# A change to a kernel

A Trainium2 kernel in raw Bass. Each change is traced through the code before it is run; then its result is given, and at the end why.

## The inputs

From the reference program:

~~~python
kernel_name = 'mk_perceiver_d1_seqx_r8_60ffd0'
~~~

The reference program's inputs, by name, type and shape:

~~~text
x: float32 [1, 128, 512]
ctx_4096: float32 [1, 2048, 512]
L0_xattn_Wq: float32 [1536, 512]
L0_xattn_Wk: float32 [384, 512]
L0_xattn_Wv: float32 [384, 512]
L0_xattn_Wo: float32 [512, 1536]
L0_attn_W_in: float32 [2048, 512]
L0_attn_conv_w: float32 [1024, 4]
L0_attn_conv_b: float32 [1024]
L0_attn_Wx: float32 [64, 1024]
L0_attn_dt_ln_w: float32 [32]
L0_attn_b_ln_w: float32 [16]
L0_attn_c_ln_w: float32 [16]
L0_attn_Wdt: float32 [1024, 32]
L0_attn_dt_bias: float32 [1024]
L0_attn_A: float32 [1024, 16]
L0_attn_D_param: float32 [1024]
L0_attn_W_out: float32 [512, 1024]
L0_ffn_gate_w: int32 [512, 1792]
L0_ffn_gate_z: int32 [4, 1792]
L0_ffn_gate_s: float32 [4, 1792]
L0_ffn_up_w: int32 [512, 1792]
L0_ffn_up_z: int32 [4, 1792]
L0_ffn_up_s: float32 [4, 1792]
L0_ffn_down_w: int32 [1792, 512]
L0_ffn_down_z: int32 [14, 512]
L0_ffn_down_s: float32 [14, 512]
~~~

## The kernel

This version passes the check below. Parts that the changes do not touch are left out, as marked.

~~~python
from contextlib import ExitStack
import concourse.bass as bass
from concourse import mybir
F32 = mybir.dt.float32
F32R = mybir.dt.float32r
I32 = mybir.dt.int32
ALU = mybir.AluOpType
ACT = mybir.ActivationFunctionType
AX_X = mybir.AxisListType.X
P = 128
T = 128
D = 512
KD = D // P
CTX = 2048
S = CTX + T
KV, G, HD = 4, 4, 96
HK = HD + 1
VW = HD + 2
CH = 256
NCH = 1 + CTX // CH
KT = S // P
NT = KV * KT
LAG = 4
NP = LAG + 1
DI = 1024
DT = DI // P
N = 16
R = 32
TAPS = 4
I = 1792
IT = I // P
GI = 4
ZC = 448
LATE = 14
SPLIT = 12
FIRST = 8
QUIET = 30
CONV = ((0,), (1,), (2, 3), (4, 5), (6, 7))
SOFT = ((0, 1), (1, 4), (4, 8))
NQ = 3 * N // 4
EARLY = 3
DT_B_C = ((0, R), (R, R + N), (R + N, R + 2 * N))
SCALE = float(HD) ** -0.5
LN_EPS = 1e-5
RMS_EPS = 1e-6
def chunk_cols(j):
    return (CTX, CTX + T) if j == 0 else ((j - 1) * CH, j * CH)
def build(nc, A, out):
    with ExitStack() as ctx:
        count = [0]
        def sem(name):
            return ctx.enter_context(nc.semaphore(name))
        def pair(name):
            return ctx.enter_context(nc.psum_tensor(name, [P, 1024], F32))
        def at(offset, name, shape, dt=F32):
            with ExitStack() as hold:
                if offset:
                    count[0] += 1
                    hold.enter_context(nc.sbuf_tensor(f"skip{count[0]}", [P, offset // 4], F32))
                return hold.enter_context(nc.sbuf_tensor(name, shape, dt))
        class Row:
            def __init__(self, start):
                self.at = start
            def put(self, name, shape, dt=F32):
                n = 4
                for s in shape[1:]:
                    n *= s
                t = at(self.at, name, shape, dt)
                self.at += (n + 31) // 32 * 32
                return t
# ... lines 71 to 91 left out
        KH = keys.put("KH", [HK, KV, S], F32R)
        kl_at = keys.at
        KL = keys.put("KL", [HK, KV, S], F32R)
        vh_at = keys.at
        VH = keys.put("VH", [P, KV, KT, VW], F32R)
        vl_at = keys.at
        VL = keys.put("VL", [P, KV, KT, VW], F32R)
        q_at = keys.at
        QH = keys.put("QH", [HK, KV, G * T], F32R)
        QL = keys.put("QL", [HK, KV, G * T], F32R)
        r_at = keys.at
        proj = Row(r_at)
        WKH, WKL, WVH, WVL = [proj.put(n, [P, KD, KV * HD], F32R) for n in ("WKH", "WKL", "WVH", "WVL")]
        HH = [proj.put(f"HH{i}", [P, KD, CH], F32R) for i in range(2)]
        HL = [proj.put(f"HL{i}", [P, KD, CH], F32R) for i in range(2)]
# ... lines 107 to 110 left out
        PH = [att.put(f"PH{i}", [P, G * T], F32R) for i in range(NP)]
        PL = [att.put(f"PL{i}", [P, G * T], F32R) for i in range(NP)]
        WO = [att.put(f"WO{i}", [HD, G, D]) for i in range(2)]
# ... lines 114 to 118 left out
        ZB = D * 4
# ... lines 120 to 177 left out
        HALF = G * T // 2
# ... lines 179 to 194 left out
        def add_aux(item):
            aux_items.append(item)
# ... lines 197 to 229 left out
        def aux_of(item):
            i = aux_index[item]
            return i % 2, i // 2
        def aux_banks(item):
            return (banks[1], banks[3]) if item == ("pr", KV - 1, 1) else aux[aux_of(item)[0]]
        def projected(h):
            pair, k = aux_of(("pr", h, 1))
            return aux_filled[pair], k + 1
        def w_row(kind, g):
            if g == KD - 1:
                return (w_gate3 if kind == "gate" else w_up3)[:, :]
            return (w_gate if kind == "gate" else w_up)[:, g, :]
        def piece(kind, g, c):
            if kind == "down":
                return w_dn[:, g, :] if g < IT - 1 else w_dnx[:, 0, :]
            return w_row(kind, g)[:, c * ZC:(c + 1) * ZC]
# ... lines 246 to 249 left out
        slots = []
        for h, turn in ((-1, (0, 1)), (0, (0, 1, 2)), (1, (0, 1, 2, 3)), (2, (1, 2, 3))):
            slots += [turn[i % len(turn)] for i in range(owner[:by_pool].count(h))]
        slots += [1, 2] + [4, 6, 7, 5] + list(range(8, 16))
        def rows_landed(u):
            return q[f"zs_in{slots[u]}"], 32 * slots[:u + 1].count(slots[u])
        def before_in_slot(u):
            return max((v for v in range(u) if slots[v] == slots[u]), default=None)
        def weights_landed(u):
            kind, g, _ = units[u]
            if kind == "down":
                return q["wdn_in"], 16 * (owner[u] + 1 if g < IT - 1 else KV + 1)
            return q["wgate_in" if kind == "gate" else "wup_in"], 16 * (1 + (g + 1) % KD)
        def zeros_at(u):
            return homes[slots[u]][:, 0, :]
        def scales_at(u):
            return homes[slots[u]][:, 1, :].bitcast(F32)
        def down_high(i):
            return w_dnH[i][:]
        def down_low(i):
            return w_dnL[:, i, :]
        def scaled_by_dve(u):
            return u >= by_pool and units[u][0] == "down"
        def scaled(u):
            n = sum(scaled_by_dve(i) for i in range(u + 1))
            return (q["deq_dve"], n) if scaled_by_dve(u) else (q["deq_pool"], u + 1 - n)
        def low_part(s):
            return q["pl_ok"], s + 1
        def u_bank(i):
            return banks[(0, 1, 6, 6, 7, 7, 0, 5)[i]]
        def bcast(k):
            return ((B_b if k < 4 else C_b)[:, 4 * (k % 4):4 * (k % 4) + 4, :],
                    banks[(0, 1, 4, 5)[k % 4]][:, :].rearrange("p (i t) -> p i t", i=4))
        def z_of(k):
            bank, col = ((5, 0), (6, T), (7, 0))[k]
            return banks[bank][:, col:col + (SOFT[k][1] - SOFT[k][0]) * T].rearrange("p (i t) -> p i t", t=T)
        def parts_before(i):
            return i + (i > 0)
        def states(i, part):
            if i < 2 or part == 0:
                return slice(part * N // 2, (part + 1) * N // 2)
            return slice(N // 2, NQ) if part == 1 else slice(NQ, N)
        def scans_before(i):
            return 2 * i + max(0, i - 2)
        def decay(i, part):
            if i == 0:
                return dA0[:, states(i, part), :]
            if part == 2:
                return dA0[:, N // 2 + 4 * (i % 2):N // 2 + 4 * (i % 2) + 4, :]
            n = states(i, part)
            return pairs[2 * part][:, 0:(n.stop - n.start) * T].rearrange("p (n t) -> p n t", t=T)
        def du_turned(k):
            return banks[(5, 3)[k]][:, 0:(2 * k + 2) * T].rearrange("p (i t) -> p i t", t=T)
        def gate_tiles(half):
            return slice(EARLY, DT // 2) if half == 0 else slice(DT // 2, DT)
        def gate_bank(half):
            n = gate_tiles(half)
            return banks[2 + half][:, (n.start - 4 * half) * T:(n.stop - 4 * half) * T].rearrange("p (i t) -> p i t", t=T)
# ... lines 308 to 310 left out
            def load(dst, src, s):
                sp_q.dma_start(dst, src).then_inc(q[s], 16)
# ... lines 313 to 339 left out
            def load_unit():
                nonlocal unit
                former = before_in_slot(unit)
                if former is not None:
                    sp_q.wait_ge(*scaled(former))
                kind, g, c = units[unit]
                n = D if kind == "down" else ZC
                for dst, src in ((zeros_at(unit), A[kind + "_z"]), (scales_at(unit), A[kind + "_s"])):
                    load(dst[:, 0:n], src[g:g + 1, c * n:(c + 1) * n].to_broadcast([P, n]), f"zs_in{slots[unit]}")
                unit += 1
# ... lines 350 to 423 left out
            def dequantise(u):
                kind, g, c = units[u]
                pool.wait_ge(*weights_landed(u))
                pool.wait_ge(*rows_landed(u))
                w = piece(kind, g, c)
                n = D if kind == "down" else ZC
                pool.tensor_tensor(w.bitcast(I32), w.bitcast(I32), zeros_at(u)[:, 0:n],
                                   ALU.subtract).then_inc(q["deq_int"], 1)
                pool.wait_ge(q["deq_int"], u + 1)
                pool.tensor_copy(w, w.bitcast(I32)).then_inc(q["deq_cast"], 1)
                pool.wait_ge(q["deq_cast"], u + 1)
                pool.tensor_tensor(w, w, scales_at(u)[:, 0:n], ALU.mult).then_inc(q["deq_pool"], 1)
# ... lines 436 to 448 left out
            def last_states(i, n):
                pool.tensor_tensor(dBu[i % 3][:, n, :], dBu[i % 3][:, n, :], C_b[:, n, :],
                                   ALU.mult).then_inc(q["yc_pool"], 1)
# ... lines 452 to 464 left out
        def _(act):
            def rstd(src, dst, e, scale=1.0):
                act.activation(dst, src, ACT.Ln, bias=e, scale=scale).then_inc(q["act_seq"], 1)
                seq[0] += 1
                act.wait_ge(q["act_seq"], seq[0])
                return act.activation(dst, dst, ACT.Exp, scale=-0.5)
            seq = [0]
            def chain(ins):
                ins.then_inc(q["act_seq"], 1)
                seq[0] += 1
                act.wait_ge(q["act_seq"], seq[0])
            def take_nT(k):
                act.wait_ge(q["nT_filled"], 2 * k)
                act.activation(x_T[:, 0:KD // 2, :], banks[4][:, 0:2 * T].rearrange("p (k t) -> p k t", k=2),
                               ACT.Copy).then_inc(q["nT_act"], 1)
# ... lines 480 to 483 left out
            def evac_aux(item):
# ... lines 485 to 487 left out
                if item[0] == "xT":
# ... lines 489 to 491 left out
                    act.sem_inc(aux_free[pair], 1)
                elif item[0] == "q":
                    for dst, v in query_moves(QH, src, item[1]):
                        last = act.activation(dst, v, ACT.Copy)
                    last.then_inc(q["q_high"], 1)
                elif item[0] == "nm":
                    act.activation(QH[HD:HK, item[1], :], src[HD:HK, :], ACT.Copy).then_inc(aux_free[pair], 1)
            evac_aux(("xT",))
# ... lines 500 to 523 left out
            for s in range(NT + LAG):
# ... lines 525 to 533 left out
                if s >= LAG and (s - LAG) % KT == KT - 1:
# ... lines 535 to 541 left out
                    if hd == KV - 2:
                        act.dma_start(w_inu[:], A["w_in"][:, :, 0:DI]).then_inc(q["winu_in"], 16)
                    elif hd == KV - 1:
                        for dst, src, done in ((w_x[:], A["w_x"], "wx_in"),
                                               (w_dt[0:R, :], A["w_dt"], "wx_in"), (w_dt[R:R + 1, :], A["dt_bias"], "wx_in"),
# ... lines 547 to 574 left out
            def gate_tanh(half):
                act.wait_ge(q["g_filled"], half + 2)
                act.activation(g_s[:, gate_tiles(half), :], gate_bank(half), ACT.Tanh, scale=0.5).then_inc(q["gs_ok"], 1)
# ... lines 578 to 582 left out
            def softplus_tail(k):
                sl = slice(*SOFT[k])
                act.wait_ge(q["delta_filled"], k + 1)
                chain(act.activation(sig[:, sl, :], z_of(k), ACT.Abs))
                chain(act.activation(sig[:, sl, :], sig[:, sl, :], ACT.Exp, scale=-1.0))
                act.activation(sig[:, sl, :], sig[:, sl, :], ACT.Ln, bias=1.0).then_inc(q["dl_a"], 1)
            def take_bcast(k):
                act.wait_ge(q["bb_filled"], k + 1)
                dst, src = bcast(k)
                act.activation(dst, src, ACT.Copy).then_inc(q["bb_act"], 1)
            softplus_tail(0)
            def decays(i, part):
                if i >= 2:
                    act.wait_ge(q["scan_ok"], scans_before(i - 1) + min(part, 1) + 1)
                n = states(i, part)
                for m in range(n.start, n.stop):
                    last = act.activation(decay(i, part)[:, m - n.start, 1:T], delta[:, i, 1:T], ACT.Exp,
                                          scale=a_par[:, i, m:m + 1])
                last.then_inc(q["dA_ok"], 1)
            def take_turned(k):
                act.wait_ge(q["dT_filled"], k + 1)
                act.activation(du_T[:, (0, 2)[k]:(2, 6)[k], :], du_turned(k), ACT.Copy).then_inc(q["dT_ok"], 1)
# ... lines 605 to 646 left out
            def weight_high(i):
                act.wait_ge(q["deq_dve"], i + 1)
                act.activation(down_high(i), w_dn[:, i, :], ACT.Copy).then_inc(q["wd_high"], 1)
# ... lines 650 to 666 left out
        def _(dve):
            seq = [0]
            def chain(ins):
                ins.then_inc(q["dve_seq"], 1)
                seq[0] += 1
                dve.wait_ge(q["dve_seq"], seq[0])
            def norm_rows(k):
                x = x_res[:, :] if k < 2 else banks[2][:, :]
                chain(dve.bn_stats(stats[:, 0:6], x))
                dve.bn_aggr(stats[:, 6:8], stats[:, 0:6]).then_inc(q["stat_ok"], 1)
                dve.wait_ge(q["stat_ok"], k + 1)
                dve.wait_ge(q["rstd_ok"], k + 1)
                for half in range(2):
                    c = slice(half * D // 2, (half + 1) * D // 2)
                    dve.tensor_scalar(x_n[:, c], x[:, c], stats[:, 6:7], norm[:, 0:1],
                                      ALU.subtract, ALU.mult).then_inc(q["xn_ok"], 1)
            def take_nT(k):
                dve.wait_ge(q["nT_filled"], 2 * k)
                dve.tensor_copy(x_T[:, KD // 2:, :], banks[5][:, 0:2 * T].rearrange("p (k t) -> p k t",
                                                                                    k=2)).then_inc(q["nT_dve"], 1)
# ... lines 687 to 690 left out
            def wk_low(half):
                k = slice(KD // 2 * half, KD // 2 * (half + 1))
                dve.wait_ge(q["wk_high"], half + 1)
                dve.tensor_tensor(WKL[:, k, :], w_raw[0][:, k, :], WKH[:, k, :].bitcast(F32),
                                  ALU.subtract).then_inc(q["wk_split"], 1)
# ... lines 696 to 706 left out
            def take_aux(item):
# ... lines 708 to 711 left out
                if item[0] == "sm":
                    dve.reciprocal(r_sum[:], a[:, 0:G]).then_inc(aux_free[pair], 1)
                    dve.wait_ge(aux_free[pair], k + 1)
                elif item[0] == "sum":
                    g = slice(G // 2 * item[1], G // 2 * (item[1] + 1))
                    dve.reciprocal(r_sum[:, g], a[:, g]).then_inc(aux_free[pair], 1)
                    dve.wait_ge(aux_free[pair], k + 1)
                elif item[0] == "pr":
                    for m, bk in enumerate((a, b)):
                        if item[1] == KV - 1 and m == 0:
                            dve.wait_ge(q["tail_ok"], item[2] + 1)
                        elif item[1] == KV - 1:
                            dve.wait_ge(aux_filled[pair], k + 1)
                        dve.scalar_tensor_tensor(x_res[:], bk[:, :], r_sum[:, 2 * item[2] + m:2 * item[2] + m + 1],
                                                 x_res[:], ALU.mult, ALU.add).then_inc(q["x_acc"], 1)
                        dve.wait_ge(q["x_acc"], G * item[1] + 2 * item[2] + m + 1)
                    dve.sem_inc(aux_free[pair], 1)
                elif item[0] == "q":
                    h = item[1]
                    dve.wait_ge(q["q_high"], h + 1)
                    for (dst, v), (high, _) in zip(query_moves(QL, a, h), query_moves(QH, a, h)):
                        last = dve.tensor_tensor(dst, v, high.bitcast(F32), ALU.subtract)
                    last.then_inc(aux_free[pair], 1)
                elif item[0] == "mx":
                    _, h, j = item
                    lo, hi = chunk_cols(j)
# ... lines 738 to 748 left out
            def take_bcast(k):
                dve.wait_ge(q["bb_filled"], k + 1)
                dst, src = bcast(k)
                dve.tensor_copy(dst, src).then_inc(q["bb_dve"], 1)
            def zero_unit():
                nonlocal unit
                kind, g, c = units[unit]
                dve.wait_ge(*weights_landed(unit))
                dve.wait_ge(*rows_landed(unit))
                w = piece(kind, g, c)
                n = D if kind == "down" else ZC
                dve.tensor_tensor(w, w.bitcast(I32), zeros_at(unit)[:, 0:n], ALU.subtract).then_inc(q["deq_sub"], 1)
                if scaled_by_dve(unit):
                    dve.wait_ge(q["deq_sub"], unit + 1 - by_pool)
                    dve.tensor_tensor(w, w, scales_at(unit)[:, 0:n], ALU.mult).then_inc(q["deq_dve"], 1)
                unit += 1
# ... lines 765 to 834 left out
            def softplus(k):
                sl = slice(*SOFT[k])
                dve.wait_ge(q["dl_a"], k + 1)
                dve.scalar_tensor_tensor(delta[:, sl, :], z_of(k), 0.0, sig[:, sl, :],
                                         ALU.max, ALU.add).then_inc(q["delta_ok"], 1)
                dve.wait_ge(q["delta_ok"], k + 1)
                dve.tensor_tensor(du[:, sl, :], delta[:, sl, :], u_c[:, sl, :], ALU.mult).then_inc(q["du_ok"], 1)
            def grow(i, half, b=None):
                n = slice(half * N // 2, (half + 1) * N // 2)
                b = B_b[:, n, :] if b is None else b[:, :].rearrange("p (n t) -> p n t", t=T)
                dve.tensor_tensor(dBu[i][:, n, :], b, du[:, i:i + 1, :].to_broadcast([P, N // 2, T]),
                                  ALU.mult).then_inc(q["dBu_dve"], 1)
# ... lines 847 to 852 left out
            def gate_out(i):
                dve.wait_ge(q["y_filled"], i + 1)
                if i >= 2:
                    dve.wait_ge(q["y2_used"], i - 1)
                y = banks[6 + i % 2][:, 0:T]
                if i < EARLY:
                    last = dve.tensor_tensor(y2[i % 2][:], y, g_first[:, i, :], ALU.mult)
                else:
                    last = dve.scalar_tensor_tensor(y2[i % 2][:], y, 0.5, g_s[:, i, :], ALU.mult, ALU.mult)
                last.then_inc(q["y2_ok"], 1)
            def gate_product(half):
                dve.wait_ge(q["gs_ok"], half + 2)
                n = gate_tiles(half)
                dve.scalar_tensor_tensor(g_s[:, n, :], g_s[:, n, :], 1.0, gate_bank(half), ALU.add,
                                         ALU.mult).then_inc(q["gm_ok"], 1)
            def scan(i, part):
                flat = dBu[i % 3][:, states(i, part), :].rearrange("p n t -> p (n t)")
                dve.wait_ge(q["dA_ok"], scans_before(i) + part + 1)
                if part == 2:
                    dve.wait_ge(q["dBu_pe"], i - 1)
                dve.tensor_tensor_scan(flat, decay(i, part).rearrange("p n t -> p (n t)"),
                                       flat if part < 2 else banks[5][:, :], 0.0, ALU.mult, ALU.add).then_inc(q["scan_ok"], 1)
            def times_c(i, lo, hi, scans):
                n = slice(lo, hi)
                dve.wait_ge(q["scan_ok"], scans_before(i) + scans)
                dve.tensor_tensor(dBu[i % 3][:, n, :], dBu[i % 3][:, n, :], C_b[:, n, :], ALU.mult).then_inc(q["yc_ok"], 1)
# ... lines 879 to 924 left out
            def weight_low(i):
                dve.wait_ge(q["wd_high"], i + 1)
                dve.tensor_tensor(down_low(i), w_dn[:, i, :], down_high(i).bitcast(F32),
                                  ALU.subtract).then_inc(q["wd_low"], 1)
# ... lines 929 to 954 left out
        def _(pe):
            def mm3(dst, wh, wl, xh, xl, start, stop):
                pe.matmul(dst, wh, xh, start=start, stop=False)
                pe.matmul(dst, wh, xl, start=False, stop=False)
                return pe.matmul(dst, wl, xh, start=False, stop=stop)
            def hold_clock(n):
                for _ in range(n):
                    pe.matmul(banks[0][:, 0:P], ident[:], ident[:], start=True, stop=True)
            def start_aux(item):
# ... lines 964 to 967 left out
                if item[0] == "xT":
                    pe.wait_ge(q["consts"], 1)
                    for k4 in range(KD):
                        pe.wait_ge(q["xn_ok"], 1 + k4 // 2)
                        last = pe.transpose(a[:, k4 * T:(k4 + 1) * T], x_n[:, k4 * P:(k4 + 1) * P], ident[:])
                elif item[0] == "q":
                    h = item[1]
                    pe.wait_ge(q["xT_copy"], 1)
                    pe.wait_ge(q[f"wq_in{h % 2}"], 16 * (h // 2 + 1))
                    for m in range(G * HD // P):
                        for k4 in range(KD):
                            last = pe.matmul(a[:, m * T:(m + 1) * T], w_raw[h % 2][:, k4, m * P:(m + 1) * P],
                                             x_nT[:, k4, :], start=(k4 == 0), stop=(k4 == KD - 1))
                elif item[0] == "mx":
                    _, h, j = item
                    lo, hi = chunk_cols(j)
# ... lines 984 to 986 left out
                    for g in range(G):
                        bk = (a, b)[g // 2]
                        w = hi - lo
                        last = pe.matmul(bk[:, (g % 2) * w:(g % 2 + 1) * w], QH[0:HD, h, g * T:(g + 1) * T],
                                         KH[0:HD, h, lo:hi], start=True, stop=True)
                elif item[0] == "nm":
                    h = item[1]
                    pe.wait_ge(q["max_ok"], h + 1)
                    pe.wait_ge(q["ident_ok"], 1)
                    for g in range(G):
                        c = G * h + g
                        last = pe.matmul(a[0:HK, g * T:(g + 1) * T], neg_max[:, c:c + HK], ident_r[:],
                                         start=True, stop=True)
                elif item[0] == "sm":
                    h = item[1]
                    pe.wait_ge(q["o_raw_ok"], h + 1)
                    for g in range(G):
                        last = pe.transpose(a[:, g:g + 1], o_raw[HD:HK, g * T:(g + 1) * T], one[HD:HK, :])
                elif item[0] == "sum":
                    pe.wait_ge(*((q["o_rest"], 1) if item[1] else (q["o_raw_ok"], KV)))
                    for g in range(G // 2 * item[1], G // 2 * (item[1] + 1)):
                        last = pe.transpose(a[:, g:g + 1], o_raw[HD:HK, g * T:(g + 1) * T], one[HD:HK, :])
                elif item[0] == "pr":
                    _, h, half = item
                    if half == 0:
# ... lines 1012 to 1024 left out
            start_aux(("xT",))
            n = 0
            for j in range(NCH):
                lo, hi = chunk_cols(j)
                w = hi - lo
                hh, hl = HH[j % 2], HL[j % 2]
                if j == 0:
                    pe.wait_ge(q["xT_copy"], 1)
                    pe.wait_ge(q["wk_in"], 16)
                else:
                    pe.wait_ge(*((q["first_low"], 1) if j == 1 else (q["ctx_split"], 2 * j - 2)))
                for part in range(kv_parts(j)):
                    if n >= 4:
                        pe.wait_ge(q["kv_free"], n - 3)
                    dst = banks[n % 4]
                    if part < 2:
                        for m in range(2 - part):
                            c = slice((2 * part + m) * P, (2 * part + m + 1) * P)
                            for k4 in range(KD):
                                if j == 0:
                                    last = pe.matmul(dst[:, m * w:(m + 1) * w], w_raw[0][:, k4, c], x_nT[:, k4, :],
                                                     start=(k4 == 0), stop=(k4 == KD - 1))
                                    continue
                                if j == 1:
                                    pe.wait_ge(q["wk_split"], 1 + k4 // 2)
                                last = mm3(dst[:, m * w:(m + 1) * w], WKH[:, k4, c], WKL[:, k4, c],
                                           hh[:, k4, 0:w], hl[:, k4, 0:w], k4 == 0, k4 == KD - 1)
                    elif j == 0:
                        pe.wait_ge(q["wv_in"], 16)
                        for k4 in range(KD):
                            last = pe.matmul(dst[:, 0:KV * HD], x_nT[:, k4, :], w_raw[1][:, k4, :],
                                             start=(k4 == 0), stop=(k4 == KD - 1))
                    else:
                        if j == 1:
                            pe.wait_ge(q["wv_split"], 1)
                        c = slice((part - 2) * P, (part - 1) * P)
                        for k4 in range(KD):
                            last = mm3(dst[:, 0:KV * HD], hh[:, k4, c], hl[:, k4, c],
                                       WVH[:, k4, :], WVL[:, k4, :], k4 == 0, k4 == KD - 1)
                    last.then_inc(q["kv_filled"], 1)
                    n += 1
                    for item in mid.get((j, part), []):
                        start_aux(item)
                for item in pre[j]:
                    start_aux(item)
            pe.wait_ge(q["kv_free"], n)
            pe.wait_ge(q["pads"], 2 * KV + 3)
            for s in range(NT + LAG):
                h, t = s // KT, s % KT
                if s < NT:
                    if t == 0:
                        pair, k = aux_of(("nm", h))
                        pe.wait_ge(aux_free[pair], k + 1)
                    if s >= 3:
                        pe.wait_ge(*low_part(s - 3))
                    kc = slice(t * P, (t + 1) * P)
                    mm3(scores[s % 3][:, :], KH[:, h, kc], KL[:, h, kc], QH[:, h, :], QL[:, h, :],
                        True, True).then_inc(q["s_filled"], 1)
                for item in step_extra[s]:
                    start_aux(item)
                v = s - LAG
                if 0 <= v < NT:
                    hd, t = v // KT, v % KT
                    pe.wait_ge(*low_part(v))
                    if t == 0 and hd >= 1:
                        pe.wait_ge(q["o_raw_ok"], hd)
                    if v >= NT - 2:
                        last = mm3(banks[2][0:HK, 0:HALF], VH[:, hd, t, 0:HK], VL[:, hd, t, 0:HK],
                                   PH[v % NP][:, 0:HALF], PL[v % NP][:, 0:HALF], False, t == KT - 1)
                        if t == KT - 1:
                            last.then_inc(q["half_done"], 1)
                            for u in (t - 1, t):
                                last = mm3(rest[0:HK, 0:HALF], VH[:, hd, u, 0:HK], VL[:, hd, u, 0:HK],
                                           PH[(v - t + u) % NP][:, HALF:], PL[(v - t + u) % NP][:, HALF:], u < t, u == t)
                            last.then_inc(q["rest_done"], 1)
                            pe.wait_ge(q["rest_done"], 1)
                            pe.sem_inc(q["head_done"], 1)
                        continue
                    last = mm3(banks[2][0:HK, :], VH[:, hd, t, 0:HK], VL[:, hd, t, 0:HK],
                               PH[v % NP][:], PL[v % NP][:], t == 0, t == KT - 1)
                    last.then_inc(q["pv_ok"], 1)
                    if t == KT - 1:
                        pe.wait_ge(q["pv_ok"], v + 1)
                        pe.sem_inc(q["head_done"], 1)
            for half in range(2):
                start_aux(("sum", half))
                start_aux(("pr", KV - 1, half))
            hold_clock(13)
            def transposes(k, fillers=0):
                for k4 in range(KD):
                    if k4 == KD // 2:
                        hold_clock(fillers)
                    pe.wait_ge(q["xn_ok"], 2 * k + 1 + k4 // 2)
                    last = pe.transpose(banks[4 + k4 // 2][:, k4 % 2 * T:(k4 % 2 + 1) * T],
                                        x_n[:, k4 * P:(k4 + 1) * P], ident[:])
                    if k4 % 2 == 1:
                        last.then_inc(q["nT_filled"], 1)
            def half_ready(k, k4):
                pe.wait_ge(q[("nT_act", "nT_dve")[k4 // 2]], k)
            transposes(1, 2)
            hold_clock(2)
            pe.wait_ge(q["winu_in"], 16)
            for i in range(DT):
                if i == 6:
                    pe.wait_ge(q["conv_ok"], 1)
                for k4 in range(KD):
                    if i == 0:
                        half_ready(1, k4)
                    last = pe.matmul(u_bank(i)[:, (i % 2) * T:(i % 2 + 1) * T], w_inu[:, k4, i * P:(i + 1) * P],
                                     x_T[:, k4, :], start=(k4 == 0), stop=(k4 == KD - 1))
                if any(i == piece[-1] for piece in CONV):
                    last.then_inc(q["u_filled"], 1)
            pe.wait_ge(q["wing_in"], 16)
            def gate_tile(i):
                if i == EARLY:
                    pe.wait_ge(q["gs_ok"], 1)
                w = (w_ing0 if i < 4 else w_ing1[i // 2 - 2])[:, :, (i if i < 4 else i % 2) * P:(i % (4 if i < 4 else 2) + 1) * P]
                for k4 in range(KD):
                    last = pe.matmul(banks[2 + i // 4][:, (i % 4) * T:(i % 4 + 1) * T], w[:, k4, :],
                                     x_T[:, k4, :], start=(k4 == 0), stop=(k4 == KD - 1))
                if i == EARLY - 1 or i % 4 == 3:
                    last.then_inc(q["g_filled"], 1)
            def x_product(p):
                pe.wait_ge(q["u_ok"], p + 1)
                for m in CONV[p]:
                    last = pe.matmul(banks[4][:, 0:R + 2 * N], u_c[:, m, :], w_x[:, m, :],
                                     start=(m == 0), stop=(m == DT - 1))
                if p == len(CONV) - 1:
                    last.then_inc(q["ssm_filled"], 1)
            gate_tile(0)
            pe.wait_ge(q["wx_in"], 48)
            x_product(0)
            gate_tile(1)
            x_product(1)
            gate_tile(2)
            for p in range(2, len(CONV)):
                x_product(p)
            gate_tile(3)
            pe.wait_ge(q["wing_late"], 32)
            gate_tile(4)
            pe.wait_ge(q["spn_ok"], 1)
            pe.transpose(banks[5][0:R, 0:T], sp[:, 0:R], ident[:]).then_inc(q["tr_filled"], 1)
            def broadcast(k, cells=range(4)):
                if k >= 4:
                    pe.wait_ge(*((q["bb_dve"], 1) if k == 4 else (q["bb_act"], k - 4)))
                for m in cells:
                    n = R + 4 * k + m
                    dst = banks[(0, 1, 4, 5)[k % 4]][:, m * T:(m + 1) * T]
                    last = pe.matmul(dst, sp[:, n:n + 1].to_broadcast([P, P]), ident[:], start=True, stop=True)
                if cells[-1] == 3:
                    last.then_inc(q["bb_filled"], 1)
            def delta_products(k):
                for i in range(*SOFT[k]):
                    last = pe.matmul(z_of(k)[:, i - SOFT[k][0], :], w_dt[:, i * P:(i + 1) * P],
                                     dt_t[:], start=True, stop=True)
                last.then_inc(q["delta_filled"], 1)
            pe.wait_ge(q["spn_ok"], 3)
            broadcast(0, range(2))
            pe.wait_ge(q["dt_ok"], 1)
            pe.wait_ge(q["dt_one"], 1)
            delta_products(0)
            broadcast(0, range(2, 4))
            broadcast(1)
            broadcast(2)
            pe.wait_ge(q["delta_ok"], 1)
            broadcast(3)
            delta_products(1)
            delta_products(2)
            for k in (4, 6):
                gate_tile(k + 1 if k == 4 else k)
                if k == 6:
                    gate_tile(k + 1)
                broadcast(k)
                broadcast(k + 1)
            def mamba_out(i):
                pe.wait_ge(q["y2_ok"], i + 1)
                if i == 0:
                    pe.wait_ge(q["gm_ok"], 1)
                    pe.wait_ge(q["wout_in"], 48)
                    pe.matmul(banks[2][:, :], ident[:], x_res[:], start=True, stop=False)
                last = pe.matmul(banks[2][:, :], y2[i % 2][:], w_out[i // 3][:, i % 3, :], start=False, stop=(i == DT - 1))
                last.then_inc(q["y2_used"], 1)
            def turn(k):
                pe.wait_ge(q["du_ok"], 2 + k)
                pe.wait_ge(*((q["gm_ok"], 2) if k else (q["scan_ok"], scans_before(2))))
                for m in range(2 * k + 2):
                    last = pe.transpose(du_turned(k)[:, m, :], du[:, 2 + 2 * k + m, :], ident[:])
                last.then_inc(q["dT_filled"], 1)
            def outer_quarter(i):
                pe.wait_ge(q["dT_ok"], 1 if i < 4 else 2)
                pe.wait_ge(q["scan_ok"], scans_before(i))
                pe.matmul(banks[5][:, :], du_T[:, i - 2, :], b_diag[:, :, :].rearrange("p n t -> p (n t)"),
                          start=True, stop=True).then_inc(q["dBu_pe"], 1)
            pe.wait_ge(q["diag_ok"], 1)
            pe.wait_ge(q["bd_ok"], 1)
            for i in range(DT):
                if 2 <= i < DT - 1:
                    outer_quarter(i + 1)
                if i < 2:
                    pe.wait_ge(q["delta_ok"], 2 + i)
                elif i < DT - 1:
                    for k in range(0 if i == 2 else i - 1, i):
                        mamba_out(k)
                else:
                    pe.wait_ge(q["y2_ok"], i - 1)
                pe.matmul(banks[6 + i % 2][:, 0:T], d_diag[:, i, :], u_c[:, i, :], start=True, stop=False)
                if 1 <= i <= 2:
                    turn(i - 1)
                if i == 1:
                    outer_quarter(2)
                pe.wait_ge(q["yc_ok"], parts_before(i) + 1)
                for m in range(N):
                    if i == 0 and m == N // 2:
                        pe.wait_ge(q["yc_ok"], 2)
                    if i < DT - 2 and m == NQ or i == DT - 2 and m == N // 2:
                        pe.wait_ge(q["yc_pool"], i + 1)
                    elif i == DT - 1 and m >= N // 2 and m % 4 == 0:
                        pe.wait_ge(q["yc_ok"], parts_before(i) + m // 4)
                    last = pe.matmul(banks[6 + i % 2][:, 0:T], ident[:], dBu[i % 3][:, m, :],
                                     start=False, stop=(m == N - 1))
                last.then_inc(q["y_filled"], 1)
            mamba_out(DT - 2)
            mamba_out(DT - 1)
            def down(m):
                for i in range(GI * m, min(GI * m + GI, IT)):
                    first, last = i == 0, i == IT - 1
                    if i < SPLIT:
                        pe.wait_ge(q["wd_low"], i + 1)
                        pe.wait_ge(q["h_low"], m + 1)
                        mm3(banks[5][:, :], h_H[:, i, :], h_L[:, i, :], down_high(i), down_low(i), first, False)
                        continue
                    pe.wait_ge(*scaled(units.index(("down", i, 0))))
                    pe.wait_ge(q["h_part"], m + 1)
                    w = w_dn[:, i, :] if i < IT - 1 else w_dnx[:, 0, :]
                    mm = pe.matmul(banks[5][:, :], h_T[:, i, :], w, start=first, stop=last)
                if m == ffn_groups() - 1:
                    mm.then_inc(q["down_filled"], 1)
            hold_clock(12)
            transposes(2)
            for m in range(ffn_groups()):
                if m == 1:
                    pe.wait_ge(q["x_new"], 1)
                if m >= 2:
                    pe.wait_ge(q["h_part"], m - 1)
                for side, kind in enumerate(("gate", "up")):
                    pe.wait_ge(*scaled(units.index((kind, KD - 2, (min(GI * m + GI, IT) * P - 1) // ZC))))
                    for c in range(min(GI, IT - GI * m)):
                        i = GI * m + c
                        for k4 in range(KD):
                            if m == side == c == 0:
                                half_ready(2, k4)
                            last = pe.matmul(banks[2 * (m % 2) + side][:, c * T:(c + 1) * T],
                                             w_row(kind, k4)[:, i * P:(i + 1) * P], x_T[:, k4, :],
                                             start=(k4 == 0), stop=(k4 == KD - 1))
                    last.then_inc(q[kind + "_filled"], 1)
                if m >= 2:
                    down(m - 2)
            for m in range(ffn_groups() - 2, ffn_groups()):
                down(m)
def ffn_groups():
    return (IT + GI - 1) // GI
def kv_parts(j):
    return 3 if j == 0 else 2 + CH // P
def key_moves(dst, src, part, lo, hi):
    w = hi - lo
    if part == 0:
        moves = [(dst[0:HD, 0:2, lo:hi], src[0:HD, 0:2 * w].rearrange("p (h t) -> p h t", h=2))]
    else:
        moves = [(dst[0:HD, 2, lo:hi], src[0:HD, 0:w])]
    third = HD // (KV - 1)
    for m in range(2 - part):
        tile = 2 * part + m
        moves.append((dst[tile * third:(tile + 1) * third, KV - 1, lo:hi], src[HD:P, m * w:(m + 1) * w]))
    return moves
def query_moves(dst, src, h):
    q32 = HD // 3
    moves = []
    for row in range(0, G * HD, q32):
        g, d = row // HD, row % HD
        m, p = row // P, row % P
        moves.append((g, d, m, p))
    whole = []
    for g, d, m, p in moves:
        if whole:
            g0, d0, m0, p0, n0 = whole[-1]
            joined = n0 + q32
            starts = d0 == p0 == 0 or (joined == 2 * q32 and d0 % (2 * q32) == p0 % (2 * q32) == 0)
            if (g, m) == (g0, m0) and starts:
                whole[-1] = (g0, d0, m0, p0, joined)
                continue
        whole.append((g, d, m, p, q32))
    return [(dst[d:d + n, h, g * T:(g + 1) * T], src[p:p + n, m * T:(m + 1) * T]) for g, d, m, p, n in whole]
def kv_items_upto(j):
    return sum(kv_parts(i) for i in range(j + 1))
def down_tiles(h):
    lo = (h * KT * VW) // D
    hi = ((h + 1) * KT * VW) // D
    return lo, (IT if h == KV - 1 else hi)
def kernel(**inputs):
    import numpy as np
    import concourse.bacc as bacc
    from concourse.bass_utils import run_bass_kernel_spmd
    def rows(a, parts=P):
        return np.ascontiguousarray(a.reshape(-1, parts, a.shape[-1]).transpose(1, 0, 2))
    v = {k: np.asarray(a) for k, a in inputs.items()}
    m = {k[8:] if k.startswith("L0_attn_") else k: a for k, a in v.items()}
    third = HD // (KV - 1)
    k_rows = [r for h in range(KV - 1) for r in (*range(h * HD, (h + 1) * HD),
                                                 *range((KV - 1) * HD + h * third, (KV - 1) * HD + (h + 1) * third))]
    data = {
        "x": v["x"][0],
        "ctx": rows(v["ctx_4096"][0].T),
        "wq": rows(v["L0_xattn_Wq"].T),
        "wk": rows(v["L0_xattn_Wk"][k_rows].T),
        "wv": rows(v["L0_xattn_Wv"].T),
        "wo": rows(v["L0_xattn_Wo"].T, HD),
        "w_in": rows(m["W_in"].T),
        "conv_w": rows(m["conv_w"]),
        "conv_b": m["conv_b"].reshape(DT, P).T,
        "a": rows(m["A"]),
        "d": m["D_param"].reshape(DT, P).T,
        "ln_dt": m["dt_ln_w"].reshape(1, R),
        "ln_b": m["b_ln_w"].reshape(1, N),
        "ln_c": m["c_ln_w"].reshape(1, N),
        "w_x": rows(m["Wx"].T),
        "w_dt": m["Wdt"].T,
        "dt_bias": m["dt_bias"].reshape(1, DI),
        "w_out": rows(m["W_out"].T),
        "gate_w": rows(v["L0_ffn_gate_w"]),
        "up_w": rows(v["L0_ffn_up_w"]),
        "down_w": rows(v["L0_ffn_down_w"]),
        "gate_z": v["L0_ffn_gate_z"], "gate_s": v["L0_ffn_gate_s"],
        "up_z": v["L0_ffn_up_z"], "up_s": v["L0_ffn_up_s"],
        "down_z": v["L0_ffn_down_z"], "down_s": v["L0_ffn_down_s"],
    }
    nc = bacc.Bacc("TRN2", target_bir_lowering=False, num_devices=1)
    arrays, aps = {}, {}
    for name, a in data.items():
        a = np.ascontiguousarray(a)
        arrays["in_" + name] = a
        aps[name] = nc.dram_tensor("in_" + name, a.shape, mybir.dt.from_np(a.dtype), kind="ExternalInput").ap()
    out = nc.dram_tensor("y", (T, D), F32, kind="ExternalOutput").ap()
    build(nc, aps, out)
    r = run_bass_kernel_spmd(nc, [arrays], core_ids=[0])
    return r.results[0]["y"].reshape(1, T, D)
~~~

## The check

Each version is built for the chip and then run in the instruction-level simulator with its race detector on. The run must end, and the outputs must be finite and agree with the reference within bounds. A version can fail by a data race, a semaphore race, a deadlock, NaN or inf, wrong values, a read of memory that it has not written, or a refusal by the build. The simulator fills memory that was never written with NaN and refuses most reads of bytes that still belong to an earlier tile. The race detector takes semaphore waits and drains, with what follows from them, as order. Queue order serves between TensorE's matmuls and transposes, except in the row-tile case below; on another engine it does not order a compute instruction's write after an earlier compute instruction's read, whatever the distance. It also counts as data races, when nothing orders them, two engines on one PSUM bank and 32-partition quadrant, reads included; two matmuls from different row tiles of one tiling mode into one bank and quadrant; and two Pool instructions in which different Q7 cores both read or both write the same 16 partitions, the cores being counted from each operand's start partition. A wait on an engine's compute instruction covers its earlier compute instructions. Most reads of SBUF or PSUM bytes last written under another tensor's name are refused, padding included.

## Change 1, to the kernel above

~~~diff
--- before.py
+++ after.py
@@ -1222,15 +1222,13 @@
                     outer_quarter(i + 1)
                 if i < 2:
                     pe.wait_ge(q["delta_ok"], 2 + i)
-                elif i < DT - 1:
-                    for k in range(0 if i == 2 else i - 1, i):
-                        mamba_out(k)
+                elif 2 < i < DT - 1:
+                    mamba_out(i - 1)
                 else:
                     pe.wait_ge(q["y2_ok"], i - 1)
                 pe.matmul(banks[6 + i % 2][:, 0:T], d_diag[:, i, :], u_c[:, i, :], start=True, stop=False)
-                if 1 <= i <= 2:
-                    turn(i - 1)
                 if i == 1:
+                    turn(0)
                     outer_quarter(2)
                 pe.wait_ge(q["yc_ok"], parts_before(i) + 1)
                 for m in range(N):
@@ -1243,6 +1241,10 @@
                     last = pe.matmul(banks[6 + i % 2][:, 0:T], ident[:], dBu[i % 3][:, m, :],
                                      start=False, stop=(m == N - 1))
                 last.then_inc(q["y_filled"], 1)
+                if i == 2:
+                    turn(1)
+                    mamba_out(0)
+                    mamba_out(1)
             mamba_out(DT - 2)
             mamba_out(DT - 1)
             def down(m):
~~~

### Trace

1. Hunks in order.
   - Hunk 1a: `for k in range(0 if i == 2 else i - 1, i): mamba_out(k)` becomes `elif 2 < i < DT - 1: mamba_out(i - 1)`. At i = 2 the else branch now runs, `pe.wait_ge(q["y2_ok"], i - 1)`. This touches bank 2, y2, y2_ok, y2_used, gm_ok and wout_in.
   - Hunk 1b: `turn(0)` stays at i = 1, before outer_quarter(2). turn(1) leaves its place before the yc waits of i = 2. This touches bank 3, du, du_ok, gm_ok and dT_filled.
   - Hunk 2: after `last.then_inc(q["y_filled"], 1)` at i = 2 come turn(1), mamba_out(0) and mamba_out(1).

2. Trips by hand.
   - i = 0 and i = 1 still wait delta_ok 2 and 3. At i = 1 the order is D matmul, turn(0), outer_quarter(2), as before.
   - i = 2: outer_quarter(3), wait y2_ok 1, D matmul into bank 6, sixteen y matmuls, y_filled = 3, turn(1), mamba_out(0), mamba_out(1).
   - i = 3: outer_quarter(4), mamba_out(2), D matmul into bank 7. i = 6: mamba_out(5). i = 7: wait y2_ok 6. The tail runs mamba_out(6) and (7).
   - Calls 0..7 occur once each, in order. `start=True` is on the identity product of call 0 and `stop` on call 7, so bank 2 keeps a single accumulation group.

3. Removed waits before the bank 6 matmul of i = 2: y2_ok 2, gm_ok 1, wout_in 48 (from mamba_out), then du_ok 3 and gm_ok 2 (from turn). Is bank 6 free? Its last y reader is gate_out(0), whose `last.then_inc(q["y2_ok"], 1)` makes 1, and the else branch waits for exactly 1. gate_out(1) reads bank 7, which i = 2 does not write. z_of(1) in bank 6 was released by delta_ok 3 at i = 1.

4. Is bank 7 free at i = 3? mamba_out(2) waits y2_ok 3, past gate_out(1). This is unchanged.

5. turn(1) writes banks[3][:, 0:512]. The reader there was gate_product(1), and turn(1) still waits gm_ok 2 and du_ok 3 itself. mamba_out(0) still carries gm_ok 1 before it overwrites bank 2. ACT reads bank 3 only after dT_filled 2. The PE matmuls between touch banks 5, 6 and 7. Both moved writes keep their own guards.

6. Does outer_quarter(3), now ahead of turn(1) by a longer stretch, need it? It was ahead already: i = 3 < 4 waits dT_ok 1 and reads du_T[:, 1], written by take_turned(0). outer_quarter(4) waits dT_ok 2; turn(1) is issued at the end of trip 2, before it.

7. Slots of y2: gate_out(2) writes y2[0] after y2_used 1, which is mamba_out(0). gate_out(3) writes y2[1] after y2_used 2. Could gate_out(2) block the PE? It first waits y_filled 3, which no longer lies behind mamba_out. The PE then needs gm_ok 2 and y2_ok 1 and 2. In the former order y_filled 3 lay behind all of those, so DVE had to issue gate_product(1) and gate_out(1) before gate_out(2). No cycle there.

8. Does gate_out(3) still see g_s? It waits y_filled 4, and trip 3 comes after turn(1) with gm_ok 2. gate_out(2) uses g_first, since 2 < EARLY.

9. The new dependency: turn(1) now sits behind yc_ok parts_before(2)+1 = 4 and yc_pool 3. Can these need dT_filled 2? outer_quarter(3) waits scan_ok scans_before(3) = 7 before the old turn(1) as well, so all decays and scans of i = 2 already had to precede take_turned(1). What remains is times_c(2), which needs scan_ok 4 + scans, and last_states(2) on Pool. A cycle would form if DVE placed scan(3, ..) before that product, with ACT placing take_turned(1) before decays(3, ..). Both queue orders are in left-out lines (605 to 646, 879 to 924), so they cannot be read here. scan(3,2) needs dBu_pe 2, which outer_quarter(3) supplies early; scan(4,2) needs dBu_pe 3, later than trip 2. No printed line forms a cycle.

10. Are counts and operands sound? y2_ok, y2_used and dT_filled have the same increments in the same order, so no wait can be met by a different increment. The moved instructions keep their operands: transposes of du with ident into PSUM, legal as before. y2[0] and y2[1] are both written before their reads, by y2_ok 1 and 2. The dBu slot of i = 2 is released by y_filled 3, after its reads.

11. Weighing: the riskiest access is the D matmul into bank 6 at i = 2, closed by the wait for y2_ok 1. The remaining doubt is a stall through unseen ACT and DVE order around take_turned(1). The printed lines show the same guards on every moved write, so a pass is forecast, with deadlock the likeliest alternative.

Verdict before the run: it passes the check (chance of passing: 75 in 100).

### Result

The version passed the check.

## Why change 1 passed

A near version failed with a data race:

~~~text
PsumBankConflict: PSUM bank conflict (core 0): DVE READ(bank3) and the earlier PE WRITE(bank3) both use PSUM bank 6, partitions 0-31, and nothing orders them: the earlier instruction is PE instruction #1336 and engine DVE is only synchronized with PE instructions through #1318.
Prior Instruction I-3955 :  PE Matmult out=[dt.float32@bank3_set:[[1024, 128], [1, 128]]] in=[dt.float32@u_c_set+256:[[1024, 128], [1, 128]], dt.float32@d_diag_set+256:[[1024, 128], [1, 128]]] start_tensor_calc=True stop_tensor_calc=False tile_size=(128, 128) tile_position=(0, 0) 
[cut]
~~~

From that version to this one:

~~~diff
--- before.py
+++ after.py
@@ -1225,5 +1225,5 @@
                 elif 2 < i < DT - 1:
                     mamba_out(i - 1)
-                elif i == DT - 1:
+                else:
                     pe.wait_ge(q["y2_ok"], i - 1)
                 pe.matmul(banks[6 + i % 2][:, 0:T], d_diag[:, i, :], u_c[:, i, :], start=True, stop=False)
~~~

`mamba_out(0)` and `mamba_out(1)` used to precede the `D` matmul of i = 2, and their `y2_ok` waits ordered that write into `banks[6]` after `gate_out(0)`'s read. The moved calls take those waits with them. What remains is the plain `else:`, which now also catches i = 2 and waits `q["y2_ok"]` for `i - 1` = 1. `gate_out(0)` posts exactly that increment, on the DVE instruction that reads bank 6.

The near version had `elif i == DT - 1:`, so i = 2 had no such wait. Its message names the write: `u_c_set+256` and `d_diag_set+256` are tile 2 of 128 columns, in PSUM bank 6. The reader is only called a DVE read; `gate_out(0)` is likely.

The deciding rule comes from the message and the PSUM page of the Trainium skill: two engines on one bank and quadrant need an order, reads included. In the kernel before the change, `mamba_out(0)` and `mamba_out(1)` gave it.

The other moved write, `turn(1)` into bank 3, carries its own waits, `du_ok` 3 and `gm_ok` 2. `mamba_out(0)` keeps `gm_ok` 1 before it overwrites bank 2. The slot reuse of `y2` still goes through `y2_used`.

The trace in hindsight. Step 3 decided it: it asked whether bank 6 is free at i = 2 and closed that with `y2_ok` 1. Two steps hold false words.

- Step 3: "z_of(1) in bank 6 was released by delta_ok 3 at i = 1". `softplus(1)` brings `delta_ok` to 2, awaited at i = 0; 3 releases bank 7. The step also lists `du_ok` 3 and `gm_ok` 2 among the removed waits before the bank 6 matmul; `turn(1)` stood after the `D` matmul of i = 2, so those two waits never preceded it, only the y matmuls.
- Step 5: "ACT reads bank 3 only after dT_filled 2". `gate_tanh(1)` reads it earlier, before `gm_ok` 2. "The PE matmuls between touch banks 5, 6 and 7": between the old and new place of `turn(1)` they write bank 6 only.

Step 9 left open a cycle through left-out ACT and DVE order; the pass settles that for this build in the simulator. The chip was not run.

To carry over. When calls that contain waits are moved later in a PE loop, list for the next PSUM write which of those waits released its bank, and check that the branch now taken at that trip still waits for the last reader.
